# Overlapping the attention prologue with the first tiles: projections per batch inside the attention pipeline, later weight staging and hi/lo splits, penalty and score work run further ahead, mask scaling moved to the Vector engine

A Trainium2 kernel in raw Bass, reviewed for correctness before it was run.

## The reference

~~~python
import numpy as np
import jax
import jax.numpy as jnp
def _softmax(x, axis=-1):
    return jax.nn.softmax(x, axis=axis)
def _gelu(x):
    return jax.nn.gelu(x, approximate=True)
def _silu(x):
    return jax.nn.silu(x)
def _sigmoid(x):
    return jax.nn.sigmoid(x)
def _layernorm(x, axis=-1, eps=1e-05):
    m = jnp.mean(x, axis=axis, keepdims=True)
    v = jnp.var(x, axis=axis, keepdims=True)
    return (x - m) / jnp.sqrt(v + eps)
def _scatter_add(tgt, idx, src, axis=0):
    return tgt.at[idx].add(src)
def _segment_sum(src, seg, n):
    return jax.ops.segment_sum(src, seg, n)
kernel_name = 'mk_xattn_ffn_d1_seqx_r4_ddef49'
def setup_inputs(seed: int=0):
    np.random.seed(seed)
    _w = jnp.asarray
    def _rec_inputs():
        import jax
        import jax.numpy as jnp
        _rk = jax.random.key(seed)
        x = 0.5 + 0.2887 * jax.random.normal(jax.random.fold_in(_rk, 1), (4, 512, 512), jnp.float32)
        _lenS = 512 - jax.random.randint(jax.random.fold_in(_rk, 7), (4,), 0, max(1, 512 // 4) + 1, jnp.int32)
        _lenS2 = 512 - jax.random.randint(jax.random.fold_in(_rk, 8), (4,), 0, max(1, 512 // 4) + 1, jnp.int32)
        _ctx_512P = jax.random.normal(jax.random.fold_in(_rk, 11), (4, 16, 128), jnp.float32)
        _ctx_512c = jax.random.dirichlet(jax.random.fold_in(_rk, 511), 0.3 * jnp.ones((16,), jnp.float32), (4, 512))
        _ctx_512t = jnp.einsum('bsk,bkd->bsd', _ctx_512c, _ctx_512P)
        _ctx_512t = _ctx_512t * jax.lax.rsqrt(jnp.mean(jnp.square(_ctx_512t)) + 1e-12) * 0.953939
        ctx_512 = 7.22013e-05 + 1.00017 * (_ctx_512t + 0.3 * jax.random.normal(jax.random.fold_in(_rk, 611), (4, 512, 128), jnp.float32))
        _validS = jnp.arange(512)[None, :] < _lenS[:, None]
        _validS2 = jnp.arange(512)[None, :] < _lenS2[:, None]
        _causal = jnp.tril(jnp.ones((512, 512), dtype=bool))
        mask_SxS2_bk1 = jnp.broadcast_to(_validS2[0:1, :], (512, 512))
        mask_BxS2_bf0 = jnp.logical_not(jnp.ones((4, 512), dtype=bool))
        return (x, ctx_512, mask_SxS2_bk1, mask_BxS2_bf0)
    x, ctx_512, mask_SxS2_bk1, mask_BxS2_bf0 = _rec_inputs()
    def _L0_xattn_setup():
        import jax, jax.numpy as jnp
        import numpy as np
        B, S, H = (8, 512, 128)
        key = jax.random.key(seed)
        kq, kk, kqc, kwq, kwk = jax.random.split(key, 5)
        q = jax.random.normal(kq, (B, S, H), dtype=jnp.float32)
        k = jax.random.normal(kk, (B, S, H), dtype=jnp.float32)
        qc_score = jax.random.uniform(kqc, (B, S, S), dtype=jnp.float32)
        attn_mask = jnp.triu(jnp.ones((S, S), dtype=bool), k=1)
        key_padding_mask = jnp.zeros((B, S), dtype=bool)
        scale = 1.0 / np.sqrt(H)
        Wq = jax.random.normal(kwq, (H, H), dtype=jnp.float32) * scale
        Wk = jax.random.normal(kwk, (H, H), dtype=jnp.float32) * scale
        bq = jnp.zeros((H,), dtype=jnp.float32)
        bk = jnp.zeros((H,), dtype=jnp.float32)
        return {'q': q, 'k': k, 'attn_mask': attn_mask, 'key_padding_mask': key_padding_mask, 'qc_score': qc_score, 'Wq': Wq, 'bq': bq, 'Wk': Wk, 'bk': bk}
    _L0_xattn_all = _L0_xattn_setup()
    _L0_xattn_in = {k: v for k, v in _L0_xattn_all.items() if k in ('Wq', 'bq', 'Wk', 'bk')}
    del _L0_xattn_all
    def _L0_ffn_setup():
        import jax, jax.numpy as jnp
        import numpy as np
        B, S, D, I, E, K = (4, 256, 512, 256, 8, 2)
        key = jax.random.key(seed)
        ks = jax.random.split(key, 7)
        def w(k, shape, fan_in):
            return jax.random.normal(k, shape, dtype=jnp.float32) * fan_in ** (-0.5)
        return {'hidden_states': jax.random.normal(ks[0], (B, S, D), dtype=jnp.float32), 'router_w': w(ks[1], (D, E), D), 'gate_up_w': w(ks[2], (E, D, 2 * I), D), 'down_w': w(ks[3], (E, I, D), I), 'shared_gate_w': w(ks[4], (D, I), D), 'shared_up_w': w(ks[5], (D, I), D), 'shared_down_w': w(ks[6], (I, D), I)}
    _L0_ffn_all = _L0_ffn_setup()
    _L0_ffn_in = {k: v for k, v in _L0_ffn_all.items() if k in ('router_w', 'gate_up_w', 'down_w', 'shared_gate_w', 'shared_up_w', 'shared_down_w')}
    del _L0_ffn_all
    return {'x': x, 'ctx_512': ctx_512, 'mask_SxS2_bk1': mask_SxS2_bk1, 'mask_BxS2_bf0': mask_BxS2_bf0, 'L0_xattn_Wq': _L0_xattn_in['Wq'], 'L0_xattn_bq': _L0_xattn_in['bq'], 'L0_xattn_Wk': _L0_xattn_in['Wk'], 'L0_xattn_bk': _L0_xattn_in['bk'], 'L0_ffn_router_w': _L0_ffn_in['router_w'], 'L0_ffn_gate_up_w': _L0_ffn_in['gate_up_w'], 'L0_ffn_down_w': _L0_ffn_in['down_w'], 'L0_ffn_shared_gate_w': _L0_ffn_in['shared_gate_w'], 'L0_ffn_shared_up_w': _L0_ffn_in['shared_up_w'], 'L0_ffn_shared_down_w': _L0_ffn_in['shared_down_w']}
def reference(x, ctx_512, mask_SxS2_bk1, mask_BxS2_bf0, L0_xattn_Wq, L0_xattn_bq, L0_xattn_Wk, L0_xattn_bk, L0_ffn_router_w, L0_ffn_gate_up_w, L0_ffn_down_w, L0_ffn_shared_gate_w, L0_ffn_shared_up_w, L0_ffn_shared_down_w):
    import jax
    import jax.numpy as jnp
    def _L0_xattn_ref(q, k, attn_mask, key_padding_mask, qc_score, Wq, bq, Wk, bk):
        import jax, jax.numpy as jnp
        import numpy as np
        B, S, H = (8, 512, 128)
        qp = jnp.einsum('bsh,oh->bso', q, Wq) + bq
        kp = jnp.einsum('bth,oh->bto', k, Wk) + bk
        scaling = jnp.asarray(float(H) ** (-0.5), dtype=qp.dtype)
        scores = jnp.einsum('bsh,bth->bst', qp, kp) * scaling
        scores = scores * qc_score
        mask = attn_mask[None, :, :] | key_padding_mask[:, None, :]
        scores = jnp.where(mask, -jnp.inf, scores)
        return jax.nn.softmax(scores, axis=-1)
    def _L0_ffn_ref(hidden_states, router_w, gate_up_w, down_w, shared_gate_w, shared_up_w, shared_down_w):
        import jax, jax.numpy as jnp
        import numpy as np
        B, S, D, I, E, K = (4, 256, 512, 256, 8, 2)
        Bb, Ss, Dd = hidden_states.shape
        x = hidden_states.reshape(-1, Dd)
        T = x.shape[0]
        shared = jax.nn.silu(x @ shared_gate_w) * (x @ shared_up_w) @ shared_down_w
        logits = x @ router_w
        top_val, top_idx = jax.lax.top_k(logits, K)
        probs = jnp.zeros_like(logits).at[jnp.arange(T)[:, None], top_idx].set(jax.nn.sigmoid(top_val))
        xin = probs.T[:, :, None] * x[None]
        gu = jnp.einsum('etd,edf->etf', xin, gate_up_w)
        gate, up = jnp.split(gu, 2, axis=-1)
        h = jax.nn.silu(gate) * up
        expert_out = jnp.einsum('eti,eid->etd', h, down_w)
        combined = shared + expert_out.sum(axis=0)
        return combined.reshape(Bb, Ss, Dd)
    x = x + _L0_xattn_ref(ctx_512, ctx_512, mask_SxS2_bk1, mask_BxS2_bf0, _layernorm(x, axis=-1), L0_xattn_Wq, L0_xattn_bq, L0_xattn_Wk, L0_xattn_bk)
    x = x + _L0_ffn_ref(_layernorm(x, axis=-1), L0_ffn_router_w, L0_ffn_gate_up_w, L0_ffn_down_w, L0_ffn_shared_gate_w, L0_ffn_shared_up_w, L0_ffn_shared_down_w)
    return x
_drawn_inputs = setup_inputs
def setup_inputs(seed=0):
    import zlib
    import numpy as np
    out = dict(_drawn_inputs(seed))
    spreads = {'L0_xattn_bq': (0.0, 0.1), 'L0_xattn_bk': (0.0, 0.1)}
    factors = {}
    for name, (base, spread) in spreads.items():
        noise = np.random.default_rng([zlib.crc32(name.encode()), seed]).standard_normal(out[name].shape)
        drawn = base * np.exp(spread * noise) if base else spread * noise
        out[name] = jnp.asarray(drawn.astype(out[name].dtype))
    for name, factor in factors.items():
        out[name] = (out[name] * factor).astype(out[name].dtype)
    return out
~~~

## The kernel before

This version passed the check below.

Parts that the change does not touch are left out, as marked.

~~~python
import numpy as np
import concourse.bass as bass
from concourse import mybir
from contextlib import ExitStack
P = 128
B, S, D, H = 4, 512, 512, 128
T = B * S
TILES = T // P
RT = S // P
KC = D // P
E, K, I = 8, 2, 256
IC = I // P
SHARED = 0
LATE = E // 2 + 2
CH = 2
ROUTED = (K * T + E * (P - 1)) // P
JOBS = TILES + ROUTED
EPS = 1e-5
SCALING = float(H) ** -0.5
BIG = 3e38
MASKED = -1e30
LAG = 2
HEAD = RT + LAG
LOOP_END = B - 1
SCRATCH = 2048
SLOTS = 4
def build(nc, x, ctx, mask, kpad, wq, bq, wk, bk, router_w, gate_up_w, down_w, sg_w, su_w, sd_w, out):
    f32r = mybir.dt.float32r
    f32, bf16, i32, u8 = mybir.dt.float32, mybir.dt.bfloat16, mybir.dt.int32, mybir.dt.uint8
    ALU, ACT, X = mybir.AluOpType, mybir.ActivationFunctionType, mybir.AxisListType.X
    x_t = x.rearrange("b (r p) d -> (b r) p d", p=P)
    out_t = out.rearrange("(t p) d -> t p d", p=P)
    xn_dram = nc.dram_tensor("xn_rows", (T, D), f32, kind="Internal").ap()
    xn_t = xn_dram.rearrange("(t p) d -> t p d", p=P)
    stack = ExitStack()
    with stack:
        def sb(name, shape, dt=f32):
            return stack.enter_context(nc.sbuf_tensor(name, shape, dt))
        def sem(name):
            return stack.enter_context(nc.semaphore(name))
        def sems(name, n=SLOTS):
            return [sem(f"{name}{i}") for i in range(n)]
        LN = E + 1 - LATE
        under = ExitStack()
        def u(name, shape, dt=f32):
            return under.enter_context(nc.sbuf_tensor(name, shape, dt))
# ... lines 47 to 113 left out
        NG = ROUTED + 1
# ... lines 115 to 121 left out
        G = old("G", [P, K * TILES, NG])
# ... lines 123 to 145 left out
        OB = qkT[:].rearrange("p (c j) -> p c j", j=P)
        R = stage[:].rearrange("p s c d -> p (s c d)")[:, 0:K * TILES * 2 * ROUTED].rearrange(
# ... lines 148 to 153 left out
        bank = [stack.enter_context(nc.psum_tensor(f"bank{i}", [P, 512], f32)) for i in range(8)]
# ... lines 155 to 195 left out
        block = stack.enter_context(nc.Block())
        def shift(q, r, by):
            return q + (r + by) // SLOTS, (r + by) % SLOTS
        def before(engine, value):
            if not isinstance(value, int):
                value = engine.snap(engine.to_reg(value))
                engine.wait_ge(c_pool, 1)
            return value
        def num(q, r):
            return SLOTS * q + r
        J0 = TILES // SLOTS
        def early(q):
            return isinstance(q, int) and q < 0
        def third(pair, place, i):
            return pair[0][:, place, CH * i:CH * (i + 1), :] if i < 2 else pair[1][:, place]
        gu_src = gate_up_w.rearrange("e (k p) f -> e p k f", p=P)
        dn_src = down_w.rearrange("e (k p) d -> e p k d", p=P)
        def chunk_number(expert, i):
            return 3 * (expert + 1) + i
        def stage_weights(engine, expert, i):
            c = chunk_number(expert, i)
            engine.wait_ge(hi_s, c - 2)
            engine.wait_ge(lo_s, c - 2)
            src = gu_src[expert, :, CH * i:CH * (i + 1), :] if i < 2 else dn_src[expert]
            for a in range(CH):
                engine.dma_start(stage[:, i, a, :], src[:, a, :]).then_inc(ld_st[i], 16)
        @block.sync
        def _(sp):
            sp.dma_start(wqk[:, 0, :], wq).then_inc(ld_small, 16)
            sp.dma_start(wqk[:, 1, :], wk).then_inc(ld_small, 16)
            sp.dma_start(bqk[:, 0:1], bq.rearrange("(p o) -> p o", o=1)).then_inc(ld_small, 16)
            sp.dma_start(bqk[:, 1:2], bk.rearrange("(p o) -> p o", o=1)).then_inc(ld_small, 16)
            sp.dma_start(ctx_in[:], ctx.rearrange("b (r p) h -> p (b r) h", p=P)).then_inc(ld_ctx, 16)
            for r in range(SLOTS):
                sp.dma_start(xin[:, r, :], x_t[r]).then_inc(ld_x[r], 16)
            sp.dma_start(rw[:], router_w.rearrange("(k p) e -> p k e", p=P)).then_inc(ld_rw, 16)
            for i in range(2):
                for half, w in enumerate((sg_w, su_w)):
                    sp.dma_start(stage[:, i, :, half * I:(half + 1) * I],
                                 w.rearrange("(k p) f -> p k f", p=P)[:, CH * i:CH * (i + 1), :]).then_inc(ld_st[i], 16)
            sp.dma_start(stage[:, 2, 0, :], sd_w.rearrange("(k p) d -> p k d", p=P)[:, 0, :]).then_inc(ld_st[2], 16)
            sp.dma_start(stage[:, 2, 1, :], sd_w.rearrange("(k p) d -> p k d", p=P)[:, 1, :]).then_inc(ld_st[2], 16)
            def weights(expert, i):
                stage_weights(sp, expert, i)
            def attention_io(q, r, last=False):
                t = num(q, r)
                sp.wait_ge(x2_s, t + 1)
                sp.dma_start(out_t[t], x2[:, r, :]).then_inc(st_x2[r], 16)
                if not last:
                    sp.dma_start(xin[:, r, :], x_t[t + SLOTS]).then_inc(ld_x[r], 16)
                sp.wait_ge(xn_s, t + 1)
                sp.dma_start(xn_t[t], xn[:, r, :]).then_inc(st_xn[r], 16)
            for i in range(3):
                weights(0, i)
            with sp.Fori(0, B - 1) as b:
                for r in range(RT):
                    attention_io(b, r)
                    if r < 3:
                        weights(b + 1, r)
            for r in range(RT):
                attention_io(B - 1, r, last=True)
                if r < 3:
                    weights(B, r)
            def shared_load(q, r):
                n = num(q, r)
                if isinstance(q, int) and q == 0:
                    sp.wait_ge(st_x2[r], 16 * B)
                else:
                    sp.wait_ge(y_s, n - SLOTS + 1)
                    sp.wait_ge(jxT_ps, n - SLOTS + 1)
                sp.wait_ge(st_xn[r], 16 * B)
                sp.dma_start(xg[:, r, :], xn_t[n]).then_inc(ld_xg[r], 16)
                sp.dma_start(x2[:, r, :], out_t[n]).then_inc(ld_x2[r], 16)
            def shared_store(q, r):
                n = num(q, r)
                sp.wait_ge(y_s, n + 1)
                sp.dma_start(out_t[n], y[:, r, :]).then_inc(st_y[r], 16)
            for r in range(SLOTS):
                shared_load(0, r)
            with sp.Fori(0, J0 - 1) as q:
                for r in range(SLOTS):
                    shared_store(q, r)
                    shared_load(q + 1, r)
            for r in range(SLOTS):
                shared_store(J0 - 1, r)
        @block.gpsimd
        def _(pool):
            steps = [0]
            def then(ins):
                steps[0] += 1
                ins.then_inc(pool_step, 1)
                pool.wait_ge(pool_step, steps[0])
            g = nc.gpsimd
            then(g.memset(ident[:], 0.0))
            then(g.affine_select(out=ident[:], in_=ident[:], compare_op=ALU.not_equal, fill=1.0, base=0,
                                 pattern=[[-1, P]], channel_multiplier=1))
            g.memset(ones[:], 1.0)
            g.memset(mhalf[:], -0.5).then_inc(c_pool, 1)
            zeros = xT[:].rearrange("p s k t -> p (s k t)")[:, 0:D]
            then(g.memset(zeros, 0.0))
            g.dma_start(out_t[TILES], zeros).then_inc(st_trash, 16)
            pool.wait_ge(ld_mask, 32)
            g.tensor_scalar(mask_pen, mask_in[:], MASKED, None, ALU.mult).then_inc(pen_ready0, 1)
            g.tensor_scalar(kpad_pen, kpad_in[:], MASKED, None, ALU.mult).then_inc(pen_ready0, 1)
            pool.wait_ge(pen_ready0, 2)
            def penalty(q, r):
                if not (isinstance(q, int) and q == 0):
                    pool.wait_ge(max_s, before(pool, num(q, r) - SLOTS + 1))
                g.tensor_tensor(pen[:, r, :], mask_pen[:, r, :], kpad_pen[:, q, :], ALU.add).then_inc(pen_s, 1)
            def inv_std(q, r, stat_s, mv, ve, ve_s, rstd, rstd_s):
                t = num(q, r)
                pool.wait_ge(stat_s, before(pool, t + 1))
                g.tensor_scalar(ve[:, r:r + 1], mv[:, r, 1:2], EPS, None, ALU.add).then_inc(ve_s, 1)
                pool.wait_ge(ve_s, before(pool, t + 1))
                g.tensor_tensor(rstd[:, r:r + 1], ve[:, r:r + 1], mhalf[:], ALU.pow).then_inc(rstd_s, 1)
            def low_part(place, i, c):
                pool.wait_ge(hi_s, before(pool, c + 1))
                g.tensor_tensor(third((gu_lo, dn_lo), place, i), stage[:, i],
                                third((gu_hi, dn_hi), place, i).bitcast(f32), ALU.subtract).then_inc(lo_s, 1)
            def step(q, r, first=False, last=False):
                if not last:
                    nq, nr = shift(q, r, 1)
                    inv_std(nq, nr, xstat, mv1, ve1, ve1_s, rstd1, rstd1_s)
                    penalty(nq, nr)
                if not first:
                    pq, pr = shift(q, r, -1)
                    inv_std(pq, pr, mv2_s, mv2, ve2, ve2_s, rstd2, rstd2_s)
                if r < 3:
                    low_part(q + 1, r, chunk_number(q, r))
            inv_std(0, 0, xstat, mv1, ve1, ve1_s, rstd1, rstd1_s)
            penalty(0, 0)
            for i in range(3):
                low_part(SHARED, i, i)
            step(0, 0, first=True)
            for r in range(1, RT):
                step(0, r)
            with pool.Fori(1, B - 1) as b:
                for r in range(RT):
                    step(b, r)
            for r in range(RT):
                step(B - 1, r, last=(r == RT - 1))
            inv_std(B - 1, RT - 1, mv2_s, mv2, ve2, ve2_s, rstd2, rstd2_s)
            def iota(dst, pattern, base_, mult):
                return g.iota(dst, pattern=pattern, base=base_, channel_multiplier=mult,
                              allow_small_or_imprecise_dtypes=True)
            pool.wait_ge(max_s, TILES)
            g.memset(jprob[:, 0:TILES], 1.0)
            g.memset(jexpert[:, 0:TILES], SHARED)
            iota(idx8, [[0, TILES], [-1, E]], E, 0).then_inc(first_table, 1)
            iota(k128, [[0, E], [P, TILES]], 0, 0)
            iota(a128[:], [[P, NG]], 1, 0)
            iota(tok1[:], [[0, K], [P, TILES]], 1, 1)
            iota(iota1[:], [[1, P]], 1, 0)
            iota(pidx[:], [[0, 1]], T + 1, 1)
            then(g.memset(triangle[:], 1.0))
            g.affine_select(out=triangle[:], in_=triangle[:], compare_op=ALU.is_gt, fill=0.0, base=0,
                            pattern=[[1, P]], channel_multiplier=-1).then_inc(consts_s, 1)
            for i in range(3):
                low_part(B + 1, i, chunk_number(B, i))
            pool.wait_ge(G_s, 1)
            pool.wait_ge(prob_s, 1)
            pool.wait_ge(lo_s, chunk_number(B, 2) + 1)
            then(g.tensor_tensor(R[:, :, 0], G[:, :, 0:ROUTED], G[:, :, 1:NG], ALU.subtract))
            then(g.tensor_tensor(R[:, :, 1], R[:, :, 0],
                                 prob[:].rearrange("p k t -> p (k t)").unsqueeze(2).to_broadcast([P, K * TILES, ROUTED]),
                                 ALU.mult))
            g.tensor_tensor(R[:, :, 0], R[:, :, 0],
                            tok1[:].rearrange("p k t -> p (k t)").unsqueeze(2).to_broadcast([P, K * TILES, ROUTED]),
                            ALU.mult).then_inc(R_s, 1)
            pool.wait_ge(table_s, 1)
            def gather(q, r):
                n = num(q, r)
                pool.wait_ge(jxT_ps, before(pool, n - SLOTS + 1))
                g.tensor_copy(gidx[:, r, :], jgather[:, bass.ds(n - TILES, 1)]).then_inc(gidx_s, 1)
                pool.wait_ge(gidx_s, before(pool, n - TILES + 1))
                g.indirect_dma_start(
                    out=xg[:, r, :], out_offset=None, in_=xn_dram,
                    in_offset=bass.IndirectOffsetOnAxis(ap=gidx[:, r, :], axis=0),
                    bounds_check=T - 1).then_inc(gt_xg[r], 16)
            def scatter(q, r, after_scatter=True):
                n = num(q, r)
                g.tensor_copy(sidx[:, r, :], jscatter[:, bass.ds(n - TILES, 1)]).then_inc(sidx_s, 1)
                pool.wait_ge(sidx_s, before(pool, n - TILES + 1))
                pool.wait_ge(y_s, before(pool, n + 1))
                if after_scatter:
                    pq, pr = shift(q, r, -1)
                    pool.wait_ge(add_y[pr], before(pool, 16 * (pq - J0 + 1)))
                g.indirect_dma_start(
                    out=out, out_offset=bass.IndirectOffsetOnAxis(ap=sidx[:, r, :], axis=0),
                    in_=y[:, r, :], in_offset=None, bounds_check=T + P - 1, compute_op=ALU.add).then_inc(add_y[r], 16)
            for r in range(SLOTS):
                gather(J0, r)
            for r in range(SLOTS):
                pool.wait_ge(st_y[r], 16 * J0)
            pool.wait_ge(st_trash, 16)
            QL = ROUTED // SLOTS
            for r in range(SLOTS):
                scatter(J0, r, after_scatter=(r > 0))
                gather(J0 + 1, r)
            with pool.Fori(J0 + 1, J0 + QL - 1) as q:
                for r in range(SLOTS):
                    scatter(q, r)
                    gather(q + 1, r)
            for r in range(SLOTS):
                scatter(J0 + QL - 1, r)
                if r < ROUTED % SLOTS:
                    gather(J0 + QL, r)
            for r in range(ROUTED % SLOTS):
                scatter(J0 + QL, r)
            for r in range(SLOTS):
                pool.wait_ge(add_y[r], 16 * (QL + (1 if r < ROUTED % SLOTS else 0)))
        @block.scalar
        def _(act):
            a = nc.scalar
            act.dma_start(mask_in[:], mask.rearrange("(r p) s -> p r s", p=P)).then_inc(ld_mask, 16)
            act.dma_start(kpad_in[:].rearrange("p b s -> p (b s)"),
                          kpad.rearrange("b s -> (b s)").partition_broadcast(P)).then_inc(ld_mask, 16)
            act.wait_ge(ld_small, 64)
            a.mul(bqk[:, 0:1], bqk[:, 0:1], SCALING).then_inc(bq_ready, 1)
            act.wait_ge(wT_ps, 1)
            a.copy(wqkT[:].rearrange("p w o -> p (w o)"), ps_proj[0][:, 0:2 * H]).then_inc(wT_ready, 1)
            act.wait_ge(bq_ready, 1)
            for b in range(B):
                act.wait_ge(ctxT_ps, b + 1)
                a.copy(ctxT[:, b % 2, :], ps_ctxT[:]).then_inc(ctxT_ready, 1)
                for w, dst in enumerate((qT, kT)):
                    act.wait_ge(proj_ps, 2 * b + w + 1)
                    a.activation(dst[:, b * S:(b + 1) * S], ps_proj[w][:], ACT.Identity, bias=bqk[:, w:w + 1],
                                 scale=SCALING if w == 0 else 1.0).then_inc(proj_ready, 1)
            def q_copy(q, r):
                t = num(q, r)
                if not (isinstance(q, int) and q == 0):
                    act.wait_ge(score_ps, t - SLOTS + 1)
                a.copy(q_tile[:, r, :], qT[:, bass.ds(P * t, P)]).then_inc(q_ready, 1)
            def expo(q, r):
                t = num(q, r)
                act.wait_ge(nbias_s, t + 1)
                a.activation(sc[:, r, :], sc[:, r, :], ACT.Exp, bias=nbias[:, r:r + 1], scale=rstd1[:, r:r + 1],
                             accum_out=rowsum[:, r:r + 1]).then_inc(exp_s, 1)
            def xnT_copy(q, r):
                t = num(q, r)
                act.wait_ge(xnT_ps, t + 1)
                a.copy(xT[:, r % 2].rearrange("p k t -> p (k t)"), ps_xnT[r % 2][:]).then_inc(xnT_ready, 1)
            def high_part(place, i, c, visit):
                act.wait_ge(ld_st[i], 32 * (visit + 1))
                a.copy(third((gu_hi, dn_hi), place, i), stage[:, i]).then_inc(hi_s, 1)
            def step(q, r, drop_q=False):
                expo(q, r)
                tq, tr = shift(q, r, -2)
                if not early(tq):
                    xnT_copy(tq, tr)
                if not drop_q:
                    q_copy(*shift(q, r, 2))
                if r < 3:
                    high_part(q + 1, r, chunk_number(q, r), q + 1)
            act.wait_ge(proj_ready, 2 * B)
            act.wait_ge(st_trash, 16)
            q_copy(0, 0)
            q_copy(0, 1)
            for i in range(3):
                high_part(SHARED, i, i, 0)
            for t in range(HEAD):
                step(t // RT, t % RT)
            with act.Fori(1, LOOP_END) as b:
                for d in range(RT):
                    step(*shift(b, LAG, d))
            for t in range(TILES - LAG, TILES):
                step(t // RT, t % RT, drop_q=True)
            xnT_copy(B - 1, RT - 2)
            xnT_copy(B - 1, RT - 1)
            act.wait_ge(logit_ps, TILES)
            a.copy(lg[:].rearrange("p t e -> p (t e)"), ps_logit[:, 0:TILES * E]).then_inc(lg_s, 1)
            def x_high(q, r):
                n = num(q, r)
                act.wait_ge(jxT_ps, n + 1)
                if not (isinstance(q, int) and n < 2):
                    act.wait_ge(g_ps, n - 1)
                bank_ = ps_xT[r % 2][:].rearrange("p (k t) -> p k t", k=KC)
                a.copy(x_hi[:, r % 2], bank_).then_inc(xhi_s, 1)
                a.copy(x_bf[:, r % 2], bank_).then_inc(xbf_s, 1)
            def h_high(q, r):
                n = num(q, r)
                act.wait_ge(hT_ps, n + 1)
                if not (isinstance(q, int) and n < 2):
                    act.wait_ge(y_ps, n - 1)
                bank_ = ps_hT[:, 0:I].rearrange("p (c t) -> p c t", c=IC)
                a.copy(h_hi[:, r % 2], bank_).then_inc(hhi_s, 1)
                a.copy(h_bf[:, r % 2], bank_).then_inc(hbf_s, 1)
            def silu(q, r):
                n = num(q, r)
                act.wait_ge(g_ps, n + 1)
                if not (isinstance(q, int) and n < 2):
                    act.wait_ge(hT_ps, n - 1)
                a.activation(h[:, r % 2, :], ps_g[r % 2][:, 0:I], ACT.Silu,
                             scale=jprob[:, bass.ds(n, 1)]).then_inc(silu_s, 1)
            def job_step(q, r, last=False):
                pq, pr = shift(q, r, -1)
                if not early(pq):
                    h_high(pq, pr)
                silu(q, r)
                if not last:
                    x_high(*shift(q, r, 1))
            act.wait_ge(first_table, 1)
            for r in range(SLOTS):
                act.wait_ge(st_xn[r], 16 * B)
            act.wait_ge(logit_ps, TILES)
            x_high(0, 0)
            act.wait_ge(top_s, 1)
            a.activation(pexp[:], top[:], ACT.Exp, scale=-1.0).then_inc(pexp_s, 1)
            for n in range(2):
                job_step(0, n)
                high_part(B + 1, n, chunk_number(B, n), B + 1)
            high_part(B + 1, 2, chunk_number(B, 2), B + 1)
            act.wait_ge(rank_ps, 1)
            a.copy(rank.rearrange("p a t e -> p (a t e)"), ps_rank[:, 0:2 * TILES * E]).then_inc(rank_s, 1)
            for n in range(2, 10):
                job_step(n // SLOTS, n % SLOTS)
            act.wait_ge(map_ps, 1)
            a.copy(amap[:].rearrange("p a j -> p (a j)"), ps_map[:, 0:2 * ROUTED]).then_inc(map_s, 1)
            for i in range(3):
                stage_weights(act, B + 1, i)
            for n in range(10, TILES):
                if n == TILES - 1:
                    act.wait_ge(table_s, 1)
                job_step(n // SLOTS, n % SLOTS)
                for c in range(2 * (n - 10), min(2 * (n - 10) + 2, 3 * LN)):
                    e, i = B + 1 + c // 3, c % 3
                    high_part(e + 1, i, chunk_number(e, i), e + 1)
                for c in range(2 * (n - 10) + 3, min(2 * (n - 10) + 5, 3 * LN)):
                    stage_weights(act, B + 1 + c // 3, c % 3)
            QF = JOBS // SLOTS
            with act.Fori(J0, QF) as q:
                for r in range(SLOTS):
                    job_step(q, r)
            for r in range(JOBS % SLOTS):
                job_step(QF, r, last=(r == JOBS % SLOTS - 1))
            h_high(QF, JOBS % SLOTS - 1)
        @block.vector
        def _(dve):
            v = nc.vector
            def x_stats(q, r):
                dve.wait_ge(ld_x[r], 16 * (q + 1))
                v.bn_stats(bn1[:, r, :], xin[:, r, :]).then_inc(bn1_s, 1)
            def x2_stats(q, r):
                dve.wait_ge(x2_s, num(q, r) + 1)
# ... lines 541 to 544 left out
            def raw_scores(q, r):
# ... lines 546 to 548 left out
                v.scalar_tensor_tensor(sc[:, r, :], xin[:, r, :], mv1[:, r, 0:1], ps_score[r % 2][:],
                                       ALU.subtract, ALU.mult).then_inc(raw_s, 1)
            def mask_and_max(q, r):
                t = num(q, r)
# ... lines 553 to 556 left out
            def neg_max(q, r):
# ... lines 558 to 560 left out
                v.scalar_tensor_tensor(nbias[:, r:r + 1], rowmax[:, r:r + 1], -1.0, rstd1[:, r:r + 1],
                                       ALU.mult, ALU.mult).then_inc(nbias_s, 1)
            def kept_sum(q, r):
                dve.wait_ge(exp_s, num(q, r) + 1)
                v.scalar_tensor_tensor(rowsum[:, r:r + 1], rowmax[:, r:r + 1], MASKED / 2, rowsum[:, r:r + 1],
                                       ALU.is_gt, ALU.mult).then_inc(rsum_s, 1)
            def inv_sum(q, r):
                dve.wait_ge(rsum_s, num(q, r) + 1)
                v.reciprocal(rinv[:, r:r + 1], rowsum[:, r:r + 1]).then_inc(rinv_s, 1)
            def residual(q, r):
# ... lines 571 to 573 left out
                v.scalar_tensor_tensor(x2[:, r, :], sc[:, r, :], rinv[:, r:r + 1], xin[:, r, :],
                                       ALU.mult, ALU.add).then_inc(x2_s, 1)
            def normal(q, r):
                t = num(q, r)
                dve.wait_ge(rstd2_s, t + 1)
                if not (isinstance(q, int) and q == 0):
                    dve.wait_ge(st_xn[r], 16 * q)
                    dve.wait_ge(xnT_ps, t - SLOTS + 1)
                v.tensor_scalar(xn[:, r, :], x2[:, r, :], mv2[:, r, 0:1], rstd2[:, r:r + 1],
                                ALU.subtract, ALU.mult).then_inc(xn_s, 1)
            def step(q, r, last=False):
                one, two = shift(q, r, -1), shift(q, r, -2)
                lag1, lag2 = not early(one[0]), not early(two[0])
                raw_scores(q, r)
# ... lines 588 to 595 left out
                if not last:
                    x_stats(*shift(q, r, 1))
                if lag1:
                    x2_stats(*one)
                if not last:
                    aggregate(*shift(q, r, 1), bn1, bn1_s, mv1, xstat)
                if lag2:
                    normal(*two)
                if lag1:
                    aggregate(*one, bn2, bn2_s, mv2, mv2_s)
            x_stats(0, 0)
            aggregate(0, 0, bn1, bn1_s, mv1, xstat)
            for t in range(HEAD):
                step(t // RT, t % RT)
            with dve.Fori(1, LOOP_END) as b:
                for d in range(RT):
                    step(*shift(b, LAG, d))
            for t in range(TILES - LAG, TILES):
                step(t // RT, t % RT, last=(t == TILES - 1))
            kept_sum(B - 1, RT - 1)
            inv_sum(B - 1, RT - 1)
# ... lines 617 to 628 left out
            def choose():
# ... lines 630 to 632 left out
                for k in range(K):
                    then(v.tensor_reduce(top[:, k], src, X, ALU.max))
                    then(v.tensor_tensor(eq, src, wide(top[:, k], [P, TILES, E]), ALU.is_equal))
                    then(v.tensor_tensor(eq, eq, idx8, ALU.mult))
                    then(v.tensor_reduce(best[:], eq, X, ALU.max))
                    then(v.tensor_tensor(oh[:, k], idx8, wide(best[:], [P, TILES, E]), ALU.is_equal))
# ... lines 639 to 643 left out
            def count():
                dve.wait_ge(consts_s, 1)
                dve.wait_ge(rank_s, 1)
                dve.wait_ge(pexp_s, 1)
                then(v.tensor_scalar(prob[:], pexp[:], 1.0, None, ALU.add))
# ... lines 649 to 687 left out
            def tables():
# ... lines 689 to 692 left out
                v.tensor_copy(jprob[:, TILES:JOBS], amap[:, 1])
                v.tensor_scalar(jscatter[:], jf[:], -1.0, None, ALU.add).then_inc(table_s, 1)
            def h_low(q, r):
                n = num(q, r)
# ... lines 697 to 701 left out
            def x_low(q, r):
# ... lines 703 to 706 left out
                v.tensor_tensor(x_lo[:, r % 2], ps_xT[r % 2][:].rearrange("p (k t) -> p k t", k=KC),
                                x_hi[:, r % 2].bitcast(f32), ALU.subtract).then_inc(xlo_s, 1)
            def low_part(expert, i):
                dve.wait_ge(hi_s, chunk_number(expert, i) + 1)
                v.tensor_tensor(third((gu_lo, dn_lo), expert + 1, i), stage[:, i],
                                third((gu_hi, dn_hi), expert + 1, i).bitcast(f32), ALU.subtract).then_inc(lo_s, 1)
            def gated(q, r):
# ... lines 714 to 717 left out
                v.scalar_tensor_tensor(h[:, r % 2, :], ps_g[r % 2][:, I:2 * I], jprob[:, bass.ds(n, 1)],
                                       h[:, r % 2, :], ALU.mult, ALU.mult).then_inc(h_s, 1)
            def y_out(q, r, shared):
                n = num(q, r)
# ... lines 722 to 724 left out
                elif not isinstance(q, int) or q > J0:
                    dve.wait_ge(add_y[r], 16 * (q - J0))
                if shared:
                    dve.wait_ge(ld_x2[r], 16 * (q + 1))
                    v.tensor_tensor(y[:, r, :], ps_y[r % 2][:], x2[:, r, :], ALU.add).then_inc(y_s, 1)
                else:
                    v.tensor_copy(y[:, r, :], ps_y[r % 2][:]).then_inc(y_s, 1)
            def job_step(q, r, shared=False, last=False):
                pq, pr = shift(q, r, -1)
                if not early(pq):
# ... lines 735 to 757 left out
            for n in range(8, 11):
                job_step(n // SLOTS, n % SLOTS, shared=True)
            tables()
            for n in range(11, TILES + 1):
                c0 = 2 * (n - 11)
                for c in range(c0, min(c0 + 2, 3 * LN)):
                    low_part(B + 1 + c // 3, c % 3)
                job_step(n // SLOTS, n % SLOTS, shared=True)
            QF = JOBS // SLOTS
            for r in range(1, SLOTS):
                job_step(J0, r)
            with dve.Fori(J0 + 1, QF) as q:
                for r in range(SLOTS):
                    job_step(q, r)
            for r in range(JOBS % SLOTS):
                job_step(QF, r, last=(r == JOBS % SLOTS - 1))
            lq, lr = QF, JOBS % SLOTS - 1
            h_low(lq, lr)
            y_out(lq, lr, False)
        @block.tensor
        def _(pe):
            tn = nc.tensor
            pe.wait_ge(c_pool, 1)
            pe.wait_ge(ld_small, 64)
            for w in range(2):
                last = tn.transpose(ps_proj[0][:, w * H:(w + 1) * H], wqk[:, w, :], ident[:])
            last.then_inc(wT_ps, 1)
            pe.wait_ge(ld_ctx, 16)
            for b in range(B):
                if b:
                    pe.wait_ge(ctxT_ready, b)
                for r in range(RT):
                    last = tn.transpose(ps_ctxT[:, r * P:(r + 1) * P], ctx_in[:, b * RT + r, :], ident[:])
                last.then_inc(ctxT_ps, 1)
                if b == 0:
                    pe.wait_ge(wT_ready, 1)
                pe.wait_ge(ctxT_ready, b + 1)
                for w in range(2):
                    if b:
                        pe.wait_ge(proj_ready, 2 * b - 1 + w)
                    tn.matmul(ps_proj[w][:], wqkT[:, w, :], ctxT[:, b % 2, :], start=True, stop=True).then_inc(proj_ps, 1)
            pe.wait_ge(proj_ready, 2 * B)
            pe.wait_ge(ld_rw, 16)
            def scores(q, r):
                t = num(q, r)
                pe.wait_ge(q_ready, t + 1)
                if not (isinstance(q, int) and num(q, r) < 2):
                    pe.wait_ge(raw_s, t - 1)
                tn.matmul(ps_score[r % 2][:], q_tile[:, r, :], kT[:, bass.ds(S * q, S)], start=True,
                          stop=True).then_inc(score_ps, 1)
            def xn_transpose(q, r):
                t = num(q, r)
                pe.wait_ge(xn_s, t + 1)
                if not (isinstance(q, int) and num(q, r) < 2):
                    pe.wait_ge(xnT_ready, t - 1)
                for k in range(KC):
                    last = tn.transpose(ps_xnT[r % 2][:, k * P:(k + 1) * P], xn[:, r, k * P:(k + 1) * P], ident[:])
                last.then_inc(xnT_ps, 1)
            def logits(q, r):
                t = num(q, r)
                pe.wait_ge(xnT_ready, t + 1)
                for k in range(KC):
                    last = tn.matmul(ps_logit[:, bass.ds(E * t, E)], xT[:, r % 2, k, :], rw[:, k, :],
                                     start=(k == 0), stop=(k == KC - 1))
                last.then_inc(logit_ps, 1)
            def step(q, r, last=False):
                if not last:
                    scores(*shift(q, r, 1))
                pq, pr = shift(q, r, -2)
                if not early(pq):
                    xn_transpose(pq, pr)
                    logits(pq, pr)
            scores(0, 0)
            for t in range(HEAD):
                step(t // RT, t % RT)
            with pe.Fori(1, LOOP_END) as b:
                for d in range(RT):
                    step(*shift(b, LAG, d))
            for t in range(TILES - LAG, TILES):
                step(t // RT, t % RT, last=(t == TILES - 1))
            for r in (RT - 2, RT - 1):
                xn_transpose(B - 1, r)
                logits(B - 1, r)
            def x_transpose(q, r):
                n = num(q, r)
                if isinstance(q, int) and q < J0:
                    pe.wait_ge(ld_xg[r], 16 * (q + 1))
                else:
                    pe.wait_ge(gt_xg[r], 16 * (q - J0 + 1))
                if not (isinstance(q, int) and num(q, r) < 2):
                    pe.wait_ge(xlo_s, n - 1)
                for k in range(KC):
# ... lines 850 to 853 left out
            def gate_up(q, r, e):
                n = num(q, r)
                pe.wait_ge(xhi_s, n + 1)
                if not (isinstance(q, int) and num(q, r) < 2):
                    pe.wait_ge(h_s, n - 1)
                for k in range(KC):
                    tn.matmul(ps_g[r % 2][:], x_hi[:, r % 2, k, :], gu_hi[:, e, k, :], start=(k == 0), stop=False)
                pe.wait_ge(xbf_s, n + 1)
                for k in range(KC):
                    tn.matmul(ps_g[r % 2][:], x_bf[:, r % 2, k, :], gu_lo[:, e, k, :], start=False, stop=False)
                pe.wait_ge(xlo_s, n + 1)
                for k in range(KC):
                    last = tn.matmul(ps_g[r % 2][:], x_lo[:, r % 2, k, :], gu_hi[:, e, k, :], start=False,
                                     stop=(k == KC - 1))
                last.then_inc(g_ps, 1)
# ... lines 869 to 877 left out
            def down(q, r):
# ... lines 879 to 892 left out
                last.then_inc(y_ps, 1)
            def job_step(q, r, last=False):
                pq, pr = shift(q, r, -1)
                e = expert(num(q, r))
# ... lines 897 to 912 left out
            tn.matmul(ps_rank[:, TILES * E:2 * TILES * E], ones[:], ohs[:].rearrange("p t e -> p (t e)"),
                      start=True, stop=True).then_inc(rank_ps, 1)
            for n in range(2, 10):
                job_step(n // SLOTS, n % SLOTS)
# ... lines 917 to 927 left out
            QF = JOBS // SLOTS
# ... lines 929 to 935 left out
_INS = ['x', 'ctx_512', 'mask_SxS2_bk1', 'mask_BxS2_bf0', 'L0_xattn_Wq', 'L0_xattn_bq', 'L0_xattn_Wk',
        'L0_xattn_bk', 'L0_ffn_router_w', 'L0_ffn_gate_up_w', 'L0_ffn_down_w', 'L0_ffn_shared_gate_w',
        'L0_ffn_shared_up_w', 'L0_ffn_shared_down_w']
def kernel(**inputs):
# ... lines 940 to 943 left out
    for name in _INS:
        a = np.ascontiguousarray(inputs[name])
        arrays[f"in_{name}"] = a
        args.append(nc.dram_tensor(f"in_{name}", a.shape, mybir.dt.from_np(a.dtype), kind="ExternalInput").ap())
    args.append(nc.dram_tensor("out_rows", (T + P, D), mybir.dt.float32, kind="ExternalOutput").ap())
# ... lines 949 to 952 left out
~~~

## The change

The change shortens the start of the kernel. Only batch 0's q/k projection runs before the first attention tile, and the other three are slotted into the first three steps of the Tensor and Scalar engines. Splitting of the shared weights moves from the prologue into the attention steps, so experts 0 to 4 move one visit later and expert 4 is staged during the first shared jobs. Scores and penalties are produced two tiles ahead, mask scaling goes to the Vector engine, and the first two x tiles are loaded before the weights.

~~~diff
--- before.py
+++ after.py
@@ -225,17 +225,19 @@
             sp.dma_start(wqk[:, 1, :], wk).then_inc(ld_small, 16)
             sp.dma_start(bqk[:, 0:1], bq.rearrange("(p o) -> p o", o=1)).then_inc(ld_small, 16)
             sp.dma_start(bqk[:, 1:2], bk.rearrange("(p o) -> p o", o=1)).then_inc(ld_small, 16)
             sp.dma_start(ctx_in[:], ctx.rearrange("b (r p) h -> p (b r) h", p=P)).then_inc(ld_ctx, 16)
-            for r in range(SLOTS):
+            for r in range(2):
                 sp.dma_start(xin[:, r, :], x_t[r]).then_inc(ld_x[r], 16)
             sp.dma_start(rw[:], router_w.rearrange("(k p) e -> p k e", p=P)).then_inc(ld_rw, 16)
             for i in range(2):
                 for half, w in enumerate((sg_w, su_w)):
                     sp.dma_start(stage[:, i, :, half * I:(half + 1) * I],
                                  w.rearrange("(k p) f -> p k f", p=P)[:, CH * i:CH * (i + 1), :]).then_inc(ld_st[i], 16)
             sp.dma_start(stage[:, 2, 0, :], sd_w.rearrange("(k p) d -> p k d", p=P)[:, 0, :]).then_inc(ld_st[2], 16)
             sp.dma_start(stage[:, 2, 1, :], sd_w.rearrange("(k p) d -> p k d", p=P)[:, 1, :]).then_inc(ld_st[2], 16)
+            for r in range(2, SLOTS):
+                sp.dma_start(xin[:, r, :], x_t[r]).then_inc(ld_x[r], 16)
             def weights(expert, i):
                 stage_weights(sp, expert, i)
             def attention_io(q, r, last=False):
                 t = num(q, r)
@@ -244,19 +246,17 @@
                 if not last:
                     sp.dma_start(xin[:, r, :], x_t[t + SLOTS]).then_inc(ld_x[r], 16)
                 sp.wait_ge(xn_s, t + 1)
                 sp.dma_start(xn_t[t], xn[:, r, :]).then_inc(st_xn[r], 16)
-            for i in range(3):
-                weights(0, i)
             with sp.Fori(0, B - 1) as b:
                 for r in range(RT):
                     attention_io(b, r)
                     if r < 3:
-                        weights(b + 1, r)
+                        weights(b, r)
             for r in range(RT):
                 attention_io(B - 1, r, last=True)
                 if r < 3:
-                    weights(B, r)
+                    weights(B - 1, r)
             def shared_load(q, r):
                 n = num(q, r)
                 if isinstance(q, int) and q == 0:
                     sp.wait_ge(st_x2[r], 16 * B)
@@ -271,9 +271,14 @@
                 sp.wait_ge(y_s, n + 1)
                 sp.dma_start(out_t[n], y[:, r, :]).then_inc(st_y[r], 16)
             for r in range(SLOTS):
                 shared_load(0, r)
-            with sp.Fori(0, J0 - 1) as q:
+            for r in range(SLOTS):
+                shared_store(0, r)
+                shared_load(1, r)
+                if r < 3:
+                    weights(B, r)
+            with sp.Fori(1, J0 - 1) as q:
                 for r in range(SLOTS):
                     shared_store(q, r)
                     shared_load(q + 1, r)
             for r in range(SLOTS):
@@ -293,11 +298,8 @@
             g.memset(mhalf[:], -0.5).then_inc(c_pool, 1)
             zeros = xT[:].rearrange("p s k t -> p (s k t)")[:, 0:D]
             then(g.memset(zeros, 0.0))
             g.dma_start(out_t[TILES], zeros).then_inc(st_trash, 16)
-            pool.wait_ge(ld_mask, 32)
-            g.tensor_scalar(mask_pen, mask_in[:], MASKED, None, ALU.mult).then_inc(pen_ready0, 1)
-            g.tensor_scalar(kpad_pen, kpad_in[:], MASKED, None, ALU.mult).then_inc(pen_ready0, 1)
             pool.wait_ge(pen_ready0, 2)
             def penalty(q, r):
                 if not (isinstance(q, int) and q == 0):
                     pool.wait_ge(max_s, before(pool, num(q, r) - SLOTS + 1))
@@ -311,30 +313,30 @@
             def low_part(place, i, c):
                 pool.wait_ge(hi_s, before(pool, c + 1))
                 g.tensor_tensor(third((gu_lo, dn_lo), place, i), stage[:, i],
                                 third((gu_hi, dn_hi), place, i).bitcast(f32), ALU.subtract).then_inc(lo_s, 1)
-            def step(q, r, first=False, last=False):
-                if not last:
+            def step(q, r):
+                fixed = isinstance(q, int)
+                if not (fixed and num(q, r) + 1 >= TILES):
                     nq, nr = shift(q, r, 1)
                     inv_std(nq, nr, xstat, mv1, ve1, ve1_s, rstd1, rstd1_s)
-                    penalty(nq, nr)
-                if not first:
+                if not (fixed and num(q, r) == 0):
                     pq, pr = shift(q, r, -1)
                     inv_std(pq, pr, mv2_s, mv2, ve2, ve2_s, rstd2, rstd2_s)
                 if r < 3:
-                    low_part(q + 1, r, chunk_number(q, r))
+                    low_part(q, r, chunk_number(q - 1, r))
+                if not (fixed and num(q, r) + 2 >= TILES):
+                    penalty(*shift(q, r, 2))
             inv_std(0, 0, xstat, mv1, ve1, ve1_s, rstd1, rstd1_s)
             penalty(0, 0)
-            for i in range(3):
-                low_part(SHARED, i, i)
-            step(0, 0, first=True)
-            for r in range(1, RT):
+            penalty(0, 1)
+            for r in range(RT):
                 step(0, r)
             with pool.Fori(1, B - 1) as b:
                 for r in range(RT):
                     step(b, r)
             for r in range(RT):
-                step(B - 1, r, last=(r == RT - 1))
+                step(B - 1, r)
             inv_std(B - 1, RT - 1, mv2_s, mv2, ve2, ve2_s, rstd2, rstd2_s)
             def iota(dst, pattern, base_, mult):
                 return g.iota(dst, pattern=pattern, base=base_, channel_multiplier=mult,
                               allow_small_or_imprecise_dtypes=True)
@@ -349,10 +351,10 @@
             iota(pidx[:], [[0, 1]], T + 1, 1)
             then(g.memset(triangle[:], 1.0))
             g.affine_select(out=triangle[:], in_=triangle[:], compare_op=ALU.is_gt, fill=0.0, base=0,
                             pattern=[[1, P]], channel_multiplier=-1).then_inc(consts_s, 1)
-            for i in range(3):
-                low_part(B + 1, i, chunk_number(B, i))
+            for c in range(6):
+                low_part(B + c // 3, c % 3, chunk_number(B - 1, c))
             pool.wait_ge(G_s, 1)
             pool.wait_ge(prob_s, 1)
             pool.wait_ge(lo_s, chunk_number(B, 2) + 1)
             then(g.tensor_tensor(R[:, :, 0], G[:, :, 0:ROUTED], G[:, :, 1:NG], ALU.subtract))
@@ -414,9 +416,9 @@
             a.mul(bqk[:, 0:1], bqk[:, 0:1], SCALING).then_inc(bq_ready, 1)
             act.wait_ge(wT_ps, 1)
             a.copy(wqkT[:].rearrange("p w o -> p (w o)"), ps_proj[0][:, 0:2 * H]).then_inc(wT_ready, 1)
             act.wait_ge(bq_ready, 1)
-            for b in range(B):
+            def projections(b):
                 act.wait_ge(ctxT_ps, b + 1)
                 a.copy(ctxT[:, b % 2, :], ps_ctxT[:]).then_inc(ctxT_ready, 1)
                 for w, dst in enumerate((qT, kT)):
                     act.wait_ge(proj_ps, 2 * b + w + 1)
@@ -438,25 +440,28 @@
                 a.copy(xT[:, r % 2].rearrange("p k t -> p (k t)"), ps_xnT[r % 2][:]).then_inc(xnT_ready, 1)
             def high_part(place, i, c, visit):
                 act.wait_ge(ld_st[i], 32 * (visit + 1))
                 a.copy(third((gu_hi, dn_hi), place, i), stage[:, i]).then_inc(hi_s, 1)
-            def step(q, r, drop_q=False):
+            def step(q, r, drop_q=False, project=None):
+                if not drop_q:
+                    q_copy(*shift(q, r, 2))
                 expo(q, r)
                 tq, tr = shift(q, r, -2)
                 if not early(tq):
                     xnT_copy(tq, tr)
-                if not drop_q:
-                    q_copy(*shift(q, r, 2))
+                if project is not None:
+                    projections(project)
                 if r < 3:
-                    high_part(q + 1, r, chunk_number(q, r), q + 1)
-            act.wait_ge(proj_ready, 2 * B)
+                    high_part(q, r, chunk_number(q - 1, r), q)
+            projections(0)
             act.wait_ge(st_trash, 16)
+            act.wait_ge(proj_ready, 2)
             q_copy(0, 0)
             q_copy(0, 1)
-            for i in range(3):
-                high_part(SHARED, i, i, 0)
             for t in range(HEAD):
-                step(t // RT, t % RT)
+                if t in (2, 3):
+                    act.wait_ge(proj_ready, 4 if t == 2 else 2 * B)
+                step(t // RT, t % RT, project=t + 1 if t + 1 < B else None)
             with act.Fori(1, LOOP_END) as b:
                 for d in range(RT):
                     step(*shift(b, LAG, d))
             for t in range(TILES - LAG, TILES):
@@ -501,16 +506,15 @@
             act.wait_ge(logit_ps, TILES)
             x_high(0, 0)
             act.wait_ge(top_s, 1)
             a.activation(pexp[:], top[:], ACT.Exp, scale=-1.0).then_inc(pexp_s, 1)
-            for n in range(2):
-                job_step(0, n)
-                high_part(B + 1, n, chunk_number(B, n), B + 1)
-            high_part(B + 1, 2, chunk_number(B, 2), B + 1)
-            act.wait_ge(rank_ps, 1)
-            a.copy(rank.rearrange("p a t e -> p (a t e)"), ps_rank[:, 0:2 * TILES * E]).then_inc(rank_s, 1)
-            for n in range(2, 10):
+            for n in range(10):
+                if n == 2:
+                    act.wait_ge(rank_ps, 1)
+                    a.copy(rank.rearrange("p a t e -> p (a t e)"), ps_rank[:, 0:2 * TILES * E]).then_inc(rank_s, 1)
                 job_step(n // SLOTS, n % SLOTS)
+                if n < 6:
+                    high_part(B + n // 3, n % 3, chunk_number(B - 1, n), B + n // 3)
             act.wait_ge(map_ps, 1)
             a.copy(amap[:].rearrange("p a j -> p (a j)"), ps_map[:, 0:2 * ROUTED]).then_inc(map_s, 1)
             for i in range(3):
                 stage_weights(act, B + 1, i)
@@ -602,8 +606,11 @@
                 if lag2:
                     normal(*two)
                 if lag1:
                     aggregate(*one, bn2, bn2_s, mv2, mv2_s)
+            dve.wait_ge(ld_mask, 32)
+            v.tensor_scalar(mask_pen, mask_in[:], MASKED, None, ALU.mult).then_inc(pen_ready0, 1)
+            v.tensor_scalar(kpad_pen, kpad_in[:], MASKED, None, ALU.mult).then_inc(pen_ready0, 1)
             x_stats(0, 0)
             aggregate(0, 0, bn1, bn1_s, mv1, xstat)
             for t in range(HEAD):
                 step(t // RT, t % RT)
@@ -782,9 +789,9 @@
             for w in range(2):
                 last = tn.transpose(ps_proj[0][:, w * H:(w + 1) * H], wqk[:, w, :], ident[:])
             last.then_inc(wT_ps, 1)
             pe.wait_ge(ld_ctx, 16)
-            for b in range(B):
+            def projections(b):
                 if b:
                     pe.wait_ge(ctxT_ready, b)
                 for r in range(RT):
                     last = tn.transpose(ps_ctxT[:, r * P:(r + 1) * P], ctx_in[:, b * RT + r, :], ident[:])
@@ -795,10 +802,8 @@
                 for w in range(2):
                     if b:
                         pe.wait_ge(proj_ready, 2 * b - 1 + w)
                     tn.matmul(ps_proj[w][:], wqkT[:, w, :], ctxT[:, b % 2, :], start=True, stop=True).then_inc(proj_ps, 1)
-            pe.wait_ge(proj_ready, 2 * B)
-            pe.wait_ge(ld_rw, 16)
             def scores(q, r):
                 t = num(q, r)
                 pe.wait_ge(q_ready, t + 1)
                 if not (isinstance(q, int) and num(q, r) < 2):
@@ -819,23 +824,31 @@
                 for k in range(KC):
                     last = tn.matmul(ps_logit[:, bass.ds(E * t, E)], xT[:, r % 2, k, :], rw[:, k, :],
                                      start=(k == 0), stop=(k == KC - 1))
                 last.then_inc(logit_ps, 1)
-            def step(q, r, last=False):
+            def step(q, r, last=False, project=None):
                 if not last:
-                    scores(*shift(q, r, 1))
+                    scores(*shift(q, r, 2))
                 pq, pr = shift(q, r, -2)
                 if not early(pq):
                     xn_transpose(pq, pr)
                     logits(pq, pr)
+                if project is not None:
+                    projections(project)
+            projections(0)
+            pe.wait_ge(proj_ready, 2)
             scores(0, 0)
+            scores(0, 1)
+            pe.wait_ge(ld_rw, 16)
             for t in range(HEAD):
-                step(t // RT, t % RT)
+                if t in (2, 3):
+                    pe.wait_ge(proj_ready, 4 if t == 2 else 2 * B)
+                step(t // RT, t % RT, project=t + 1 if t + 1 < B else None)
             with pe.Fori(1, LOOP_END) as b:
                 for d in range(RT):
                     step(*shift(b, LAG, d))
             for t in range(TILES - LAG, TILES):
-                step(t // RT, t % RT, last=(t == TILES - 1))
+                step(t // RT, t % RT, last=True)
             for r in (RT - 2, RT - 1):
                 xn_transpose(B - 1, r)
                 logits(B - 1, r)
             def x_transpose(q, r):
~~~

## The check

The check is the build for the chip, then a run in the instruction-level simulator with its race detector on. The run must end, and the outputs must be finite and agree with the reference within bounds. The ways it can end:

A. it passes
B. a data race: two accesses to the same memory (SBUF, PSUM or DRAM) that nothing orders, a PSUM bank conflict among them
C. a semaphore race: a wait that different increments can meet, or an increment or clear that is not ordered with a wait and can change what the wait sees
D. deadlock or hang: instructions wait on each other for ever, whether the build finds the cycle, the simulator stops, or the run times out
E. NaN or inf turns up in an output or on the way
F. wrong values: finite, but they differ from the reference by more than the check allows
G. a read of memory that was never written or still holds another tile's data, or an access out of bounds
H. the build refuses the kernel: no space, an operand or instruction that the hardware rules do not allow, or a check of the builder such as low-precision accumulation
I. the chip stops the program with an error

## The review, before the run

Constants: TILES=16, RT=SLOTS=4, B=4, HEAD=6. The Fori loops on ACT, PE and DVE cover tiles 6 to 13, and tiles 14 and 15 are the tail.

**Projections.** PE and ACT both run batch 0 first, then batches 1, 2, 3 in steps 0, 1, 2.
- `ps_ctxT` reuse is held by `pe.wait_ge(ctxT_ready, b)`, and `ps_proj[w]` by `2 * b - 1 + w`.
- `ctxT[:, b % 2]` is rewritten only after ACT has waited on `proj_ps` for batch b-2.
- `scores` in step t is tile t+2. Batch 0 needs proj_ready 2, tile 4 (t=2) needs 4, and 8 is waited at t=3. The waits match.
- `q_copy` uses the same thresholds on ACT.

**Scores two ahead.** `scores(t+2)` waits `raw_s` ≥ t+1, so tile t has left `ps_score[t%2]`. `q_copy(t+2)` waits `score_ps` ≥ t-1, so tile t-2 has left its `q_tile` slot. PE issues scores for tiles 0 and 1, then 2 to 15, which is 16 in all. ACT makes 16 q copies.

**Penalty.** `penalty(0,0)` and `penalty(0,1)` come first, then tile t+2 in step t until t=13, giving 16. Slot reuse waits `max_s` ≥ t-1, the consumer of tile t-2. `mask_pen` and `kpad_pen` are now written by DVE with `pen_ready0`, and Pool waits for 2 before reading. DVE waits `ld_mask` 32 itself.

**Weight chunks.** Chunk 3·place+i is consistent everywhere.
- SP stages the shared weights, experts 0–2 in the loop, expert 3 in the tail, and expert 4 after `shared_load(1, r)`.
- ACT splits chunks 0–11 in attention and 12–17 for n<6. `ld_st[i]` ≥ 32·(visit+1) fits two 16-increments per visit.
- Pool makes low parts 0–11 in `step`, then 12–17.
- A stage slot is refilled after `hi_s` and `lo_s` ≥ c-2, the previous occupant.
- `R` overlays `stage`. Pool still waits `lo_s` ≥ 18, and ACT stages expert 5 only after `map_ps`.
- Low parts on DVE cannot stand in for Pool's counts, because ACT waits `lo_s` ≥ 18 before any chunk-18 high part.

**Deadlock in attention.**
- ACT step t waits on DVE's `neg_max(t)`, then on PE's transpose of tile t-2. That transpose follows DVE step t, which needs ACT only through `expo(t-1)`.
- Pool's `low_part` in step t waits on ACT step t. The work behind it is `penalty(t+2)`, needed by DVE step t+2, so there is no cycle.
- SP's chunk for tile t is issued after xn tile t-4, which DVE step t-2 makes.

**Deadlock in the shared jobs.**
- ACT at n=3 needs chunk 15, so SP needs `y_s` ≥ 1, `hi_s` ≥ 13 and `lo_s` ≥ 13. `y_out(0)` depends on ACT only through its job 1, and chunk 12 is split at n=0.
- n=4 needs `y_s` ≥ 2 (ACT job 2). n=5 needs `y_s` ≥ 3 (ACT job 3) and `hi_s` ≥ 15 (n=2).
- `shared_load(1, r)` precedes `weights(B, r)`, so x tiles 4 to 6 do not wait on their own slot's refill.
- Pool publishes `consts_s` before the low parts, and the rank copy at n=2 precedes the new waits.
- DVE code before job 3 must not wait on `R_s` or `lo_s` 18. The visible order gives no reason for such a wait, but part of `count` is hidden.

**SP counts.** Stores run for q=0 unrolled, 1–2 in the loop and 3 in the tail. That gives four per slot, matching `st_y` ≥ 16·J0.

**Indices, operands and numerics.** Symbolic places stay between 1 and 3. `kpad_pen[:, b+1]` reaches 3. The arithmetic is the same. DVE reads u8 and scales in fp32.

**Least trust.** The PSUM assignments and SBUF overlays are hidden and unchanged. Before, projections ended ahead of every score, so `ps_proj`, `ps_ctxT` or `ctx_in` could have shared storage with attention buffers. Three projection banks, two score banks, two transpose banks and one logit bank fit the eight exactly, so sharing is not needed there. PSUM banks are 2 KiB per partition (Trainium skill, "PSUM — Partial Sum Buffer"), so a full [P,512] fp32 tile fills one. `ctx_in` could still overlay a tile such as `sc`, but no visible line says so.

A 0.74, B 0.10, C 0.02, D 0.05, E 0.01, F 0.04, G 0.02, H 0.02, I 0.00

Forecast: A

## The result

The version passed the check.

## An earlier try

An earlier version of this change deadlocked:

~~~text
DeadlockException: Deadlock detected!
simulate(): machine quiescent with 13 timeline(s) still parked — deadlock:
  core 0 I-1103: parked on SemWait { wait: SyncWait { sync_type: semaphore, id: 150, ant_name: Some("proj_ready"), wait_mode: sem_ge_imm, wait_value: Some(8), wait_reg: None }, receive_overhead_ns: 4 }
  core 0 I-126: parked on SemWait { wait: SyncWait { sync_type: semaphore, id: 169, ant_name: Some("xn_s"), wait_mode: sem_ge_reg, wait_value: None, wait_reg: Some("SP_tmp_110") }, receive_overhead_ns: 0 }
  core 0 I-1717: parked on SemWait { wait: SyncWait { sync_type: semaphore, id: 165, ant_name: Some("exp_s"), wait_mode: sem_ge_imm, wait_value: Some(3), wait_reg: None }, receive_overhead_ns: 7 }
  core 0 I-1719: parked on DeviceAcquire { device: Engine { engine: DVE, component: WAIT_STAGE }, role: OTHER, parts: DeviceParts { mask: 65535, mode: 0 } }
  core 0 I-2598: parked on SemWait { wait: SyncWait { sync_type: semaphore, id: 150, ant_name: Some("proj_ready"), wait_mode: sem_ge_imm, wait_value: Some(8), wait_reg: None }, receive_overhead_ns: 12 }
[cut]
~~~

From that version to this one:

~~~diff
--- before.py
+++ after.py
@@ -452,20 +452,20 @@
                     projections(project)
                 if r < 3:
                     high_part(q, r, chunk_number(q - 1, r), q)
             projections(0)
             act.wait_ge(st_trash, 16)
             act.wait_ge(proj_ready, 2)
             q_copy(0, 0)
             q_copy(0, 1)
             for t in range(HEAD):
-                if t == 2:
-                    act.wait_ge(proj_ready, 2 * B)
+                if t in (2, 3):
+                    act.wait_ge(proj_ready, 4 if t == 2 else 2 * B)
                 step(t // RT, t % RT, project=t + 1 if t + 1 < B else None)
             with act.Fori(1, LOOP_END) as b:
                 for d in range(RT):
                     step(*shift(b, LAG, d))
             for t in range(TILES - LAG, TILES):
                 step(t // RT, t % RT, drop_q=True)
             xnT_copy(B - 1, RT - 2)
             xnT_copy(B - 1, RT - 1)
             act.wait_ge(logit_ps, TILES)
@@ -834,20 +834,20 @@
                     logits(pq, pr)
                 if project is not None:
                     projections(project)
             projections(0)
             pe.wait_ge(proj_ready, 2)
             scores(0, 0)
             scores(0, 1)
             pe.wait_ge(ld_rw, 16)
             for t in range(HEAD):
-                if t == 2:
-                    pe.wait_ge(proj_ready, 2 * B)
+                if t in (2, 3):
+                    pe.wait_ge(proj_ready, 4 if t == 2 else 2 * B)
                 step(t // RT, t % RT, project=t + 1 if t + 1 < B else None)
             with pe.Fori(1, LOOP_END) as b:
                 for d in range(RT):
                     step(*shift(b, LAG, d))
             for t in range(TILES - LAG, TILES):
                 step(t // RT, t % RT, last=True)
             for r in (RT - 2, RT - 1):
                 xn_transpose(B - 1, r)
                 logits(B - 1, r)
~~~

## Which parts matter

Each of these was run through the same check:

- the change without its part at lines 254 to 299 (from `weights(b + 1, r)`) of the kernel before: failed with a data race ("RaceCondition: Single-core race (core 0) / WRITE(pens) without proper synchronization with prior op WRITE(pens) which is DVE instruction #1, but this WRITE is only synchronized with DVE instructions through #0. / Prior Instruction I-1612 : DVE TensorScalarPtr wait:S[ld_mask]>=32 out=[dt.bfloat16@pens_set:[[6144, 128], [1, 2048]]] in=[dt.uint8@mask_in_set:[[2048, 128], [1, 2048]], -1000000000000000000000000000000] op0=AluOpType.mult reverse0=False op1=AluOpType.bypass reverse1=False apply_transpose=False is_tensor_scalar_addr=False is_scalar_tensor_tensor")
- the change without its part at lines 799 to 837 (from `pe.wait_ge(proj_ready, 2 * B)`) of the kernel before: deadlocked ("DeadlockException: Deadlock detected! / simulate(): machine quiescent with 20 timeline(s) still parked — deadlock: /   core 0 I-1071: parked on SemWait { wait: SyncWait { sync_type: semaphore, id: 147, ant_name: Some("ctxT_ps"), wait_mode: sem_ge_imm, wait_value: Some(1), wait_reg: None }, receive_overhead_ns: 8 }")

## Why

**Projections in steps.** `step(..., project=t + 1 if t + 1 < B else None)` makes step 0 run batch 1, step 1 batch 2 and step 2 batch 3, on the Tensor and Scalar engines alike. Each batch adds two to `proj_ready`. Before step 2 at most 6 can arrive, and before step 3 at most 8.

The final waits are 4 at t=2 and 8 at t=3. Step 2 needs batch 1, because `scores(*shift(q, r, 2))` is tile 4 there, so 4 is enough.

The earlier try waited for 8 at t=2 on both engines. In code order both waits stand before `step` of tile 2, and that step holds the only calls of `projections(3)`. The value stays at 6, so neither engine can go on. The report lists two waits on `proj_ready` with value 8. The wait on `exp_s` ≥ 3 follows from this: the third `exp_s` increment is `expo` of tile 2, which the Scalar engine issues behind its blocked wait. The printed diff alters only these two waits, so they decide this point.

**Calls on the Tensor engine.** Without the part from `pe.wait_ge(proj_ready, 2 * B)`, the batch loop has become `def projections(b)` but nothing on that engine calls it. `ctxT_ps` never rises, and the report shows a wait for `ctxT_ps` ≥ 1. This shows that the definition and the calls belong together. It does not test running scores two tiles ahead.

**Scores two ahead.** In step t the Tensor engine issues `scores(t+2)`, which waits for `q_ready` ≥ t+3, and then the transpose of tile t-2. The Scalar engine runs `q_copy(t+2)` first, then `expo`, then `xnT_copy(t-2)`.

`q_copy` has to come ahead of `xnT_copy` here. With it behind `xnT_copy`, the Scalar engine at t=2 would have made 4 copies and would wait for the transpose of tile 0. That transpose stands behind `scores` of tile 4, which waits for `q_ready` ≥ 5. This slip was not run.

The score bank is safe because `scores(t+2)` waits for `raw_s` ≥ t+1. Tile t has then left `ps_score[t % 2]`.

**Mask scaling.** Only the Vector engine writes `mask_pen` and `kpad_pen` now, after `ld_mask` ≥ 32. Pool reads them after `pool.wait_ge(pen_ready0, 2)`.

Leaving out the part at lines 254 to 299 restores Pool's two `tensor_scalar` writes while the Vector engine keeps its own. Both wait only for `ld_mask`, so nothing orders them. The detector reports two writes of `pens`, the earlier one from the Vector engine. The later engine is not named, but the printed code leaves only Pool. The part also holds most of the SP staging changes, and the report at the first race says nothing about those.

**Weights one visit later.** SP stages expert b after tile 4b+r. For experts 0 to 2 the Scalar and Pool engines split it at step 4(b+1)+r, and `ld_st[i]` ≥ `32 * (visit + 1)` matches two loads per visit. A stage slot is refilled only after `hi_s` and `lo_s` reach c-2, when its former chunk c-3 has been split both ways.

On the Scalar engine chunks 0 to 11 fall in attention and 12 to 17 in jobs 0 to 5; Pool splits 12 to 17 in one loop after `consts_s`. Pool writes `R`, which overlays `stage`, only after `lo_s` ≥ 18.

**Not settled.** No run isolates the weight delay, the penalty lead or the `q_copy` order. Most of the PSUM and SBUF assignments are left out of the print. The check reported no conflict among them in the simulated run, but that does not show how they are laid out.

## On a chip

The Trainium skill, "ScalarE: Activation LUTs", measures `Exp` up to 165 ULP off, and in the code the softmax feeds the router's choice by `ALU.is_equal`, where a near tie could turn the other way. The change leaves that arithmetic as it was. Nothing shown gives the time it saves.

## The review in hindsight

The forecast A was right. The step that decided it was counting projections against the tiles that need them: "Batch 0 needs proj_ready 2, tile 4 (t=2) needs 4, and 8 is waited at t=3. The waits match." That is the place where the earlier try deadlocked. The review did not state the other half, that only 6 can have arrived before step 2, though it listed batches 1, 2 and 3 in steps 0, 1 and 2, from which this follows. The penalty paragraph was right about the mask scaling too, with one writer and a wait for two increments.

One real gap lies in the attention deadlock paragraph. It says of the transpose of tile t-2: "That transpose follows DVE step t, which needs ACT only through `expo(t-1)`." On the Tensor engine that transpose also stands behind `scores(t+2)`, which waits for `q_copy(t+2)` on the Scalar engine. The loop is open because `q_copy(*shift(q, r, 2))` now comes before `xnT_copy` in the Scalar `step`. The review did not name that line as the reason.

## What to carry to other kernels

When work from a prologue is moved into pipeline steps, count for every wait both the value its reader needs and the highest value that can have arrived by that place in code order. A total such as `2 * B` that was right after the whole prologue can never be met on an engine that waits for it ahead of its own step with the last piece. When an operation moves to another engine, check that the old writer is gone, since a leftover one can be an unordered second write. When a loop body becomes a function, check that every engine still calls it.
